# A change to a kernel

A Trainium2 kernel in raw Bass. Each change is traced through the code before it is run; then its result is given, and at the end why.

## The inputs

From the reference program:

~~~python
kernel_name = 'mk_hybrid_d2_jaxref_r8_10b596'
~~~

The reference program's inputs, by name, type and shape:

~~~text
L0_attn_a_x: float32 [1, 2048, 128]
L0_attn_a_W_in: float32 [3072, 128]
L0_attn_a_b_in: float32 [3072]
L0_attn_a_W_out: float32 [128, 1024]
L0_attn_a_b_out: float32 [128]
L0_attn_b_qkv_w: float32 [384, 128]
L0_attn_b_qkv_b: float32 [384]
L0_attn_b_kn_g: float32 [8]
L0_attn_b_kn_b: float32 [8]
L0_attn_b_vn_g: float32 [8]
L0_attn_b_vn_b: float32 [8]
L0_attn_b_temperature: float32 [16, 1, 1]
L0_attn_b_attn_bias: float32 [16, 8, 8]
L0_attn_b_p1_w: float32 [128, 128]
L0_attn_b_p1_b: float32 [128]
L0_attn_b_p2_w: float32 [128, 128]
L0_attn_b_p2_b: float32 [128]
L0_ffn_gate_w1: float32 [128, 128]
L0_ffn_gate_b1: float32 [128]
L0_ffn_gate_w2: float32 [8, 128]
L0_ffn_gate_b2: float32 [8]
L0_ffn_W1: float32 [512, 128]
L0_ffn_b1: float32 [512]
L0_ffn_W2: float32 [128, 512]
L0_ffn_b2: float32 [128]
L0_ffn_TW1: float32 [8, 512, 128]
L0_ffn_Tb1: float32 [8, 512]
L0_ffn_TW2: float32 [8, 128, 512]
L0_ffn_Tb2: float32 [8, 128]
L1_attn_a_Wq: float32 [128, 128]
L1_attn_a_bq: float32 [128]
L1_attn_a_Wk: float32 [128, 128]
L1_attn_a_bk: float32 [128]
L1_attn_a_Wv: float32 [128, 128]
L1_attn_a_bv: float32 [128]
L1_attn_a_Wo: float32 [128, 128]
L1_attn_a_bo: float32 [128]
L1_attn_b_ln_g: float32 [128]
L1_attn_b_ln_b: float32 [128]
L1_attn_b_qkv_w: float32 [384, 128]
L1_attn_b_qkv_b: float32 [384]
L1_attn_b_gate_w: float32 [128, 128]
L1_attn_b_gate_b: float32 [128]
L1_attn_b_proj_w: float32 [128, 128]
L1_attn_b_proj_b: float32 [128]
L1_ffn_W_r: float32 [128, 128]
L1_ffn_W_k: float32 [128, 128]
L1_ffn_W_v: float32 [128, 128]
L1_ffn_mu_r: float32 [128]
L1_ffn_mu_k: float32 [128]
~~~

## The kernel

This version passes the check below. Parts that the changes do not touch are left out, as marked.

~~~python
from contextlib import ExitStack
import numpy as np
import concourse.bass as bass
from concourse import mybir
ALU = mybir.AluOpType
ACT = mybir.ActivationFunctionType
AX_X = mybir.AxisListType.X
F32 = mybir.dt.float32
F32R = mybir.dt.float32r
BF16 = mybir.dt.bfloat16
P = 128
T = 2048
CW = 512
NC = T // CW
NT = T // P
EPS = 1e-5
HEADS = 16
# ... lines 18 to 20 left out
    def sb(self, name, shape, dt=F32):
        return self.stack.enter_context(self.nc.sbuf_tensor(f"{self.prefix}_{name}", shape, dt))
    def ps(self, name, shape, dt=F32):
        return self.stack.enter_context(self.nc.psum_tensor(f"{self.prefix}_{name}", shape, dt))
    def sem(self, name):
        return self.stack.enter_context(self.nc.semaphore(f"{self.prefix}_{name}"))
def chunk(c):
    return slice(c * CW, (c + 1) * CW)
def tile(t):
    return slice(t * P, (t + 1) * P)
# ... lines 31 to 35 left out
def layernorm(nc, norm, const, x, out):
    b = NC * norm.runs
    norm.runs += 1
    with ExitStack() as stack:
# ... lines 40 to 47 left out
        with nc.Block(no_gpsimd_drain=True) as block:
# ... lines 49 to 69 left out
            def _(act):
                def square(c):
                    act.wait_ge(norm.centred, b + c + 1)
                    nc.scalar.activation(sq[:, chunk(c)], cen[:, chunk(c)], ACT.Square).then_inc(norm.squared, 1)
                def root(c):
                    act.wait_ge(norm.var, b + c + 1)
                    nc.scalar.activation(std[:, c], var[:, c, 0:4], ACT.Sqrt, bias=const["eps"][:]).then_inc(norm.std, 1)
                square(0)
                for c in range(1, NC):
                    square(c)
                    root(c - 1)
                root(NC - 1)
            @block.vector
            def _(dve):
# ... lines 84 to 103 left out
                scale(NC - 1)
KD = 64
PAIRS = HEADS * KD // P
MAX_W = 2 * CW
SLOTS = 3
PROBS = 4
# ... lines 110 to 132 stand in the diff
            plan += [item[1] for item in late if item[0] < 0]
            late = [item for item in late if item[0] >= 0]
            due = (kt + 1) * len(ahead) // keys
            if c == 0 or kt < keys - 1:
                plan += ahead[emitted:due]
# ... lines 138 to 143 left out
def attention_a(nc, const, x, n, w_pairs, bias_pairs, value_bias, out_bias, trig):
    plan = pair_schedule()
    fills = [p for p in plan if p[1]]
    fill_no = {p: i for i, p in enumerate(fills)}
    dve_slots = {p: i for i, p in enumerate([p for p in fills if p[1] == "dve"])}
    act_slots = {p: i for i, p in enumerate([p for p in fills if p[1] == "act"])}
# ... lines 150 to 156 stand in the diff
        return max(0, kt - 4 * c) * P
    pool_adds = [k for k in step_no if k[1] % 2 == 0 and (k[1] > 0 or k[0] == 0)]
    dve_adds = [k for k in step_no if k[1] % 2 == 1 and (k[1] > 1 or k[0] == 0)]
    added_no = {k: i for adds in (pool_adds, dve_adds) for i, k in enumerate(adds)}
# ... lines 161 to 169 stand in the diff
        cos, sin = trig[:, 0], trig[:, 1]
        obias = s.sb("out_bias", [P, 1])
        t1 = s.sb("turned", [P, 2, CW])
        t2 = s.sb("straight", [P, 2, CW])
        y = s.sb("rotated", [P, 2, CW])
        q_hi = [s.sb(f"q_hi{h}", [P, T], F32R) for h in range(2)]
        q_lo = [s.sb(f"q_lo{h}", [KD + 1, T], F32R) for h in range(2)]
        k_st = [s.sb(f"k_stack{h}", [P, T], F32R) for h in range(2)]
        k_one = [s.sb(f"k_one{h}", [KD + 1, T], F32R) for h in range(2)]
        v = s.sb("values", [P, NT, P])
        part = s.sb("part_max", [P, NC, 2, 4, 2])
        mx = s.sb("maxima", [P, NC, 2, 4])
        rows = s.sb("max_rows", [8, 2, P], F32R)
        probs = s.sb("probs", [P, PROBS, 2, CW])
# ... lines 184 to 195 stand in the diff
        turned = s.sem("rope_turned")
        rotated = s.sem("rope_rotated")
        hi_done = s.sem("hi_written")
        lo_done = s.sem("lo_written")
        part_done = s.sem("part_max_done")
        max_done = s.sem("max_done")
        row_loaded = s.sem("max_rows_loaded")
        value_done = s.sem("value_products")
        pool_added = s.sem("added_even")
# ... lines 205 to 237 stand in the diff
                            no = fill_no[p]
                            if no >= SLOTS:
                                before = fills[no - SLOTS]
                                if before[1] == "dve":
                                    pe.wait_ge(dve_read, i * ND + dve_slots[before] + 1)
                                else:
                                    pe.wait_ge(act_read, i * NA + act_slots[before] + 1)
                            sl = slot[:, no % SLOTS]
                        if kind == "rope":
                            _, _, which, c = p
                            for b in range(2):
# ... lines 249 to 269 stand in the diff
                                                            start=False, stop=True)
                        elif kind == "turn":
                            c = p[2]
                            pe.wait_ge(max_done, i * NC + c + 1)
                            last = nc.tensor.transpose(sl[0:8, 0, 0:P], mx[:, c].rearrange("p h j -> p (h j)"),
                                                       const["ident"][:])
                        elif kind == "score":
# ... lines 277 to 283 stand in the diff
                            diagonal = kt >= 4 * c
                            for h in range(2):
                                nc.tensor.matmul(sl[:, h, a:], k_st[h][:, tile(kt)], q_hi[h][:, q0:q0 + m],
                                                 start=True, stop=False)
                                last = nc.tensor.matmul(sl[:, h, a:], k_one[h][:, tile(kt)], q_lo[h][:, q0:q0 + m],
                                                        start=False, stop=not diagonal)
                                if diagonal:
                                    last = nc.tensor.matmul(sl[:, h, a:a + P], const["ident_bf"][:], const["mask_k"][:],
                                                            start=False, stop=True)
                        elif kind == "value":
                            _, _, c, kt = p
                            step = step_no[(c, kt)]
                            pe.wait_ge(act_read, i * NA + act_slots[("score", "act", c, kt)] + 1)
                            if kt == 0 and c < 2:
# ... lines 298 to 303 stand in the diff
                                                        probs[:, step % PROBS, h, a:],
                                                        start=(kt == 0), stop=(kt == 4 * c + 3))
                            last.then_inc(value_done, 1)
                        elif kind == "den":
                            c = p[2]
                            pe.wait_ge(pool_added, i * NPA + added_no[(c, 4 * c + 2)] + 1)
                            pe.wait_ge(dve_added, i * NDA + added_no[(c, 4 * c + 3)] + 1)
                            if c == 0:
                                pe.wait_ge(cleared, i + 1)
                            for h in range(2):
                                o = sl[KD * h:KD * h + KD, 0]
                                nc.tensor.matmul(o, const["ones"][:, 0:KD], acc_p[:, c % 2, h], start=True, stop=False)
                                last = nc.tensor.matmul(o, const["ones"][:, 0:KD], acc_d[:, c % 2, h],
# ... lines 317 to 322 stand in the diff
                            last.then_inc(filled, 1)
                    pe.wait_ge(dve_read, (i + 1) * ND)
# ... lines 325 to 344 stand in the diff
                        sl = slot[:, fill_no[p] % SLOTS]
                        if p[0] == "turn":
                            c = p[2]
                            if c >= 2:
                                act.wait_ge(row_loaded, i * NC * 32 + (c - 1) * 32)
                            else:
# ... lines 351 to 366 stand in the diff
                                act.wait_ge(dve_added, i * NDA)
                            a = first(c, kt)
                            nc.scalar.activation(probs[:, step % PROBS, :, a:], sl[:, :, a:], ACT.Exp,
# ... lines 370 to 404 stand in the diff
                        dve.wait_ge(act_read, i * NA + act_slots[("score", "act", c, kt)] + 1)
                        k = added_no[(c, kt)]
                        dve.wait_ge(dve_added, i * NDA + k)
                        a = first(c, kt)
                        src = probs[:, step_no[(c, kt)] % PROBS, :, a:]
                        dst = acc_d[:, c % 2, :, a:]
                        if kt == 1:
                            nc.vector.memset(acc_d[:, c % 2, :, 0:a], 0.0).then_inc(cleared, 1)
# ... lines 413 to 419 stand in the diff
                            nc.vector.tensor_tensor(dst, dst, src, ALU.add).then_inc(dve_added, 1)
                    parts = 0
                    for p in plan:
                        kind = p[0]
                        if kind == "value":
# ... lines 425 to 430 stand in the diff
                        sl = slot[:, no % SLOTS]
                        dve.wait_ge(filled, i * NF + no + 1)
                        if kind == "rope":
                            _, _, which, c = p
                            k = i * NC * 2 + 2 * c + which
                            nc.vector.scalar_tensor_tensor(t1[:, which], sl[:, 1], bias[:, 2 * which + 1:2 * which + 2],
                                                           cos[:, chunk(c)], ALU.add, ALU.mult).then_inc(turned, 1)
                            nc.vector.scalar_tensor_tensor(t2[:, which], sl[:, 0], bias[:, 2 * which:2 * which + 1],
                                                           sin[:, chunk(c)], ALU.add, ALU.mult).then_inc(dve_read, 1)
                            dve.wait_ge(turned, k + 1)
                            dve.wait_ge(dve_read, i * ND + dve_slots[p] + 1)
                            if c:
                                dve.wait_ge(hi_done, i * NC * 8 + (c - 1) * 8 + 4 * which + 4)
# ... lines 444 to 465 stand in the diff
                            c, j = qt // 4, qt % 4
                            keys = min(MAX_W, (qt + 1) * P - g * MAX_W)
                            o = part[:, c, h, j, g:g + 1] if c >= 2 else mx[:, c, h, j:j + 1]
                            nc.vector.tensor_reduce(o, sl.rearrange("p b m -> p (b m)")[:, 0:keys], AX_X,
                                                    ALU.max).then_inc(dve_read, 1)
                            if qt % 4 == 3 and h == 1 and g == qt // 8:
                                dve.wait_ge(dve_read, i * ND + dve_slots[p] + 1)
                                if c >= 2:
# ... lines 474 to 487 stand in the diff
                                                    ALU.add).then_inc(dve_read, 1)
                dve.wait_ge(dve_read, PAIRS * ND)
                nc.vector.tensor_scalar(x[:], x[:], obias[:, 0:1], None, ALU.add).then_inc(x_biased, 1)
HD = P // HEADS
PARTS = 3
TERMS = [(0, 0), (0, 1), (1, 0), (0, 2), (2, 0), (1, 1)]
KROWS = len(TERMS) * HD
PAIRS_H = HEADS // 2
QUADS = HEADS // 4
GROUPS = NT * NC
# ... lines 498 to 504 stand in the diff
        rest = s.sb("rest", [P, 2, T])
        parts = s.sb("parts", [P, 2, PARTS, T], BF16)
        acc = s.ps("acc", [P, 8, CW])
        projected = s.sem("projected")
        full_done = s.sem("full_done")
        hi_done = s.sem("hi_done")
# ... lines 511 to 517 stand in the diff
            @block.tensor
            def _(pe):
                for i, (w, c) in enumerate(items):
                    nc.tensor.matmul(acc[:, i], (wq, wk)[w], n[:, chunk(c)], start=True,
                                     stop=True).then_inc(projected, 1)
                for g in range(4):
                    pe.wait_ge(full_done, g + 1)
                    for j in range(4):
                        last = nc.tensor.matmul(acc[:, g, tile(j)], n[:, tile(4 * g + j)], wv, start=True, stop=True)
                    last.then_inc(projected, 1)
            @block.vector
            def _(dve):
# ... lines 530 to 543 left out
                for g in range(4):
                    dve.wait_ge(projected, 8 + g + 1)
                    nc.vector.tensor_tensor(v[:, 4 * g:4 * g + 4], acc[:, g].rearrange("p (t e) -> p t e", t=4),
                                            bv[:, None, :].broadcast_to([P, 4, P]), ALU.add).then_inc(v_read, 1)
            @block.scalar
            def _(act):
                for i, (w, c) in enumerate(items):
                    act.wait_ge(full_done, i + 1)
                    nc.scalar.activation(parts[:, w, 0, chunk(c)], full[:, w, chunk(c)], ACT.Copy).then_inc(hi_done, 1)
# ... lines 553 to 558 stand in the diff
                for w in range(2):
                    sp.dma_start(scratch[w, 0], parts[:, w, 0]).then_inc(stored, 16)
                sp.wait_ge(mid_done, len(items))
                for w in range(2):
                    sp.dma_start(scratch[w, 1], parts[:, w, 1]).then_inc(stored, 16)
                sp.wait_ge(lo_done, len(items))
                for w in range(2):
                    sp.dma_start(scratch[w, 2], parts[:, w, 2]).then_inc(stored, 16)
                sp.wait_ge(stored, 2 * PARTS * 16)
def stack_parts(nc, q_stack, scratch, k_scratch):
    with ExitStack() as stack:
# ... lines 570 to 573 left out
        with nc.Block(no_gpsimd_drain=True) as block:
            def load(eng, w, dst):
                for t, term in enumerate(TERMS):
                    src = scratch[w, term[w]].rearrange("(pair par d) x -> par d pair x", par=2, d=HD)
                    for par in range(2):
                        r = 64 * par + HD * t
                        eng.dma_start(dst[r:r + HD], src[par]).then_inc(stacked, 16)
            @block.sync
            def _(sp):
                load(sp, 1, k_stack)
                sp.wait_ge(stacked, 2 * len(TERMS) * 16 * 2)
                for par in range(2):
                    sp.dma_start(k_scratch[par], k_stack[64 * par:64 * par + KROWS]).then_inc(stored, 16)
                sp.wait_ge(stored, 32)
            @block.scalar
            def _(act):
                load(act, 0, q_stack)
def softmax_over_heads(nc, const, x, q_stack, v, k_scratch, w_out, b_out):
# ... lines 592 to 598 stand in the diff
        ex = s.sb("exps", [P, 2, HEADS, CW])
        total = s.sb("total", [P, 2, CW])
        rtot = s.sb("r_total", [P, 2, CW])
        slot = s.ps("slot", [P, 2, 2, CW])
# ... lines 603 to 609 stand in the diff
        summed = s.sem("summed")
        logged = s.sem("logged")
# ... lines 612 to 615 left out
        zeroed = s.sem("zeroed")
# ... lines 617 to 620 left out
        BODY = 8
# ... lines 622 to 637 left out
        with nc.Block(no_gpsimd_drain=True) as block:
            @block.sync
# ... lines 640 to 647 stand in the diff
                    for b in range(2):
                        last_step = 8 * i + 4 * b + 3
                        sp.wait_ge(filled, SL * (exp_pass(last_step) + 1))
                        sp.wait_ge(k_loaded[b], 32)
# ... lines 652 to 659 stand in the diff
                                              v[:, bass.ts(kt, 1)].rearrange("p o (j r d) -> p (o j) r d", j=4, r=4)
                                              [:, :, r]).then_inc(v_copied, 1)
                def emit(step, base, phase, turns):
# ... lines 663 to 665 left out
                    gp = (phase - 1) % BODY
                    if gp % 4 == 0:
# ... lines 668 to 674 stand in the diff
                                            rtot[:, gp % 2, None, :].broadcast_to([P, HEADS - DVE_HEADS, CW]),
                                            ALU.mult).then_inc(pool_scaled, 1)
                loop(pool, emit)
            @block.tensor
            def _(pe):
                def scores(phase, first_fill, shifted, between=None):
                    kt_buf, c = (phase % BODY) // 4, phase % 4
                    for j in range(SL):
                        b = j % 2
                        if not (isinstance(first_fill, int) and first_fill + j < 2):
# ... lines 685 to 692 stand in the diff
                                                        start=False, stop=True)
                        last.then_inc(filled, 1)
                        if between and j % 2 == 1:
                            between(j // 2)
                def emit(step, base, phase, turns):
                    if step == 0 and isinstance(base, int) and base == 0:
                        for c in range(NC):
                            last = nc.tensor.matmul(acc[:, c], const["zero_bf"][0:32], q_stack[0:32, 0, chunk(c)],
# ... lines 701 to 738 left out
            def _(act):
# ... lines 740 to 772 left out
                act.wait_ge(zeroed, 1)
                for c in range(NC):
# ... lines 775 to 780 stand in the diff
                    for k, m in enumerate((8, 4, 2, 1)):
                        if k:
                            dve.wait_ge(tree, 4 * g + k)
                        elif not (isinstance(g, int) and g < 2):
                            dve.wait_ge(filled, SL * (exp_pass(g - 2) + 1))
                        o = r[:, 0:m] if m > 1 else mx[:, b:b + 1]
                        nc.vector.tensor_tensor(o, r[:, 0:m], r[:, m:2 * m], ALU.max).then_inc(tree, 1)
# ... lines 788 to 922 left out
        old = s.sb("before", [P, 2, T])
# ... lines 924 to 936 left out
        value = s.sem("value_products")
# ... lines 938 to 941 left out
            def _(pool):
                pool.wait_ge(rested, 1)
                for c in range(NC):
                    for m in range(2):
                        nc.gpsimd.tensor_scalar(old[:, m, chunk(c)], n[:, c * CW:(c + 1) * CW], rest[:, m:m + 1], 0.0,
                                                ALU.mult, ALU.add).then_inc(scaled, 1)
# ... lines 948 to 968 left out
            def _(pe):
                for c in range(NC):
                    for m in range(2):
                        pe.wait_ge(mixed, 2 * c + m + 1)
                        nc.tensor.matmul(ps[:, 4 * m + c], (w["r"], w["k"])[m], xm[:, m, chunk(c)], start=True,
                                         stop=True).then_inc(product, 1)
                for c in range(NC):
                    pe.wait_ge(squared, c + 1)
                    pe.wait_ge(gated, c + 1)
                    nc.tensor.matmul(ps[:, c], w["v"], k2[:, chunk(c)], start=True, stop=True).then_inc(value, 1)
            @block.scalar
            def _(act):
                for c in range(NC):
                    act.wait_ge(product, 2 * c + 1)
                    nc.scalar.activation(r[:, chunk(c)], ps[:, c], ACT.Sigmoid).then_inc(gated, 1)
                    act.wait_ge(product, 2 * c + 2)
                    nc.scalar.activation(k[:, chunk(c)], ps[:, 4 + c], ACT.Relu).then_inc(relu, 1)
# ... lines 986 to 1053 left out
            def _(act):
                for half in range(2):
                    t = slice(HALF * half, HALF * half + HALF)
                    act.wait_ge(step, STEPS * half + 3)
                    nc.scalar.activation(sq[:, t], cen[:, t], ACT.Square).then_inc(squared, 1)
                    act.wait_ge(step, STEPS * half + 4)
                    nc.scalar.activation(std[:, t], var[:, t], ACT.Sqrt, bias=const["eps"][:],
                                         scale=1.0 / HD).then_inc(rooted, 1)
                for c in range(NC):
                    act.wait_ge(p1_ps, c + 1)
                    nc.scalar.activation(h[:, chunk(c)], ps[:, 1 + c], ACT.Gelu, bias=vec["p1_b"]).then_inc(gelu, 1)
# ... lines 1065 to 1165 left out
            def _(act):
                for c in range(NC):
                    act.wait_ge(gate_ps, c + 1)
                    nc.scalar.activation(gate[:, chunk(c)], ps[:, c], ACT.Sigmoid, bias=vec["gate_b"]).then_inc(gated, 1)
                for i, (m, c) in enumerate(items):
                    act.wait_ge(low_done, i + 1)
                    nc.scalar.activation(ex[:, m, chunk(c)], low[:, m, chunk(c)], ACT.Exp).then_inc(ex_done, 1)
            @block.gpsimd
            def _(pool):
                nc.gpsimd.memset(v_ext[:, :, P:2 * P], 1.0).then_inc(ones_in, 1)
# ... lines 1176 to 1207 left out
        k_tile = s.sb("k_tile", [P, 2, P])
        v_pad = s.sb("v_padded", [P, 2, HEADS, 32])
# ... lines 1210 to 1214 left out
        rden = s.sb("r_den", [P, T])
# ... lines 1216 to 1220 left out
        cleared = s.sem("cleared")
# ... lines 1222 to 1362 left out
        self.sem = scope.sem(f"{label}_loaded")
# ... lines 1364 to 1367 left out
            def _(sp):
                for k in self.names:
                    sp.dma_start(self.tiles[k][:], self.dram[k]).then_inc(self.sem, 16)
# ... lines 1371 to 1373 left out
            def _(sp):
                sp.wait_ge(self.sem, 16 * len(self.names))
        return self.tiles
CONST_NAMES = ("mean", "ones", "ident", "eps", "causal", "ident_bf", "neg_ident_bf", "mask_q", "mask_k", "zeros_bf")
def build(nc, dram, out):
    q_part_scratch = nc.dram_tensor("part_scratch", (2, PARTS, P, T), BF16, kind="Internal").ap()
    k_scratch = nc.dram_tensor("k_scratch", (2, KROWS, PAIRS_H, T), BF16, kind="Internal").ap()
    with ExitStack() as stack:
# ... lines 1382 to 1393 left out
            def _(sp):
                sp.dma_start(x[:], dram["x"]).then_inc(x_loaded, 16)
                sp.wait_ge(x_loaded, 16)
            @block.vector
            def _(dve):
                nc.vector.memset(n_pad[:, 0:1], 0.0).then_inc(n_cleared, 1)
                dve.wait_ge(n_cleared, 1)
# ... lines 1401 to 1430 left out
        with ExitStack() as inner:
            si = Scope(nc, inner, "l1a")
            weights = Loads(nc, si, dram, ("hs_w", "hs_vec", "hs_v_b"), "l1a")
            weights.start()
# ... lines 1435 to 1444 stand in the diff
            si = Scope(nc, inner, "l1b")
            weights = Loads(nc, si, dram, ("mix_w", "mix_mu", "la_w", "la_vec", "la_v_b", "la_mask", "la_head_cols",
                                           "la_ones_pad"), "l1b")
            weights.start()
# ... lines 1449 to 1473 left out
            def _(sp):
                sp.dma_start(out, x[:]).then_inc(stored, 16)
                sp.wait_ge(stored, 16)
# ... lines 1477 to 1500 left out
    rows = lambda r: np.broadcast_to(r, (P,) + r.shape)
    cols = lambda *v: np.stack(v, 1)
    weights = lambda *w: np.concatenate([m.T for m in w], 1)
# ... lines 1504 to 1545 left out
def kernel(**inputs):
# ... lines 1547 to 1550 left out
    dram = {k: nc.dram_tensor(f"in_{k}", v.shape, mybir.dt.from_np(v.dtype), kind="ExternalInput").ap()
# ... lines 1552 to 1556 left out
~~~

## The check

Each version is built for the chip and then run in the instruction-level simulator with its race detector on. The run must end, and the outputs must be finite and agree with the reference within bounds. A version can fail by a data race, a semaphore race, a deadlock, NaN or inf, wrong values, a read of memory that it has not written, or a refusal by the build. The simulator fills memory that was never written with NaN and refuses most reads of bytes that still belong to an earlier tile.

## Change 1, to the kernel above

~~~diff
--- before.py
+++ after.py
@@ -110,23 +110,22 @@
 LAG = 2
 PAIR_COLS = 6 * P
 def pair_schedule():
-    plan = [("rope", "dve", w, c) for c in range(NC) for w in range(2)]
-    plan += [("v", "dve", g) for g in range(2)]
-    def maxima(c):
-        return [("max", "dve", h, qt, g) for qt in range(4 * c, 4 * c + 4) for h in range(2)
-                for g in range(qt // 8 + 1)]
-    plan += maxima(0)
-    plan += [("turn", "act", 0)]
+    def needs(c):
+        return ([("rope", "dve", 0, c), ("rope", "dve", 1, c), ("hi", None, 0, c), ("v", "dve", c), ("hi", None, 1, c),
+                 ("lo", None, 0, c), ("lo", None, 1, c)] +
+                [("max", "dve", h, qt, g) for qt in range(4 * c, 4 * c + 4) for h in range(2)
+                 for g in range(qt // 8 + 1)])
+    plan = needs(0) + [("turn", "act", 0)]
     late = []
     for c in range(NC):
         keys = 4 * c + 4
-        ahead = (maxima(c + 1) if c + 1 < NC else [])
+        ahead = (needs(c + 1) if c + 1 < NC else [])
         emitted = 0
         for kt in range(keys):
             plan.append(("score", "act", c, kt))
             late.append([LAG, ("value", None, c, kt)])
             if kt == keys - 1:
-                late.append([LAG + 2, ("den", "dve", c)])
+                late.append([LAG + 2, ("den", "act", c)])
                 late.append([LAG + 5, ("out", "dve", c)])
             for item in late:
                 item[0] -= 1
@@ -150,7 +149,6 @@
     scores = [p for p in plan if p[0] == "score"]
     step_no = {p[2:]: i for i, p in enumerate(scores)}
     NF, ND, NA, NS = len(fills), len(dve_slots), len(act_slots), len(scores)
-    VALUE_FILLS = fill_no[("v", "dve", 1)] + 1
     def width(c, kt):
         return CW - first(c, kt)
     def first(c, kt):
@@ -161,9 +159,10 @@
     for c in range(1, NC):
         added_no[(c, 0)], added_no[(c, 1)] = added_no[(c, 2)], added_no[(c, 3)]
     NPA, NDA = len(pool_adds), len(dve_adds)
+    last_needed = max(dve_slots[("rope", "dve", 1, NC - 1)], dve_slots[("v", "dve", NC - 1)]) + 1
     with ExitStack() as stack:
         s = Scope(nc, stack, "aa")
-        w = s.sb("weights", [P, PAIR_COLS])
+        w = s.sb("weights", [P, 5 * P])
         wo = s.sb("out_weights", [P, P])
         bias = s.sb("bias", [P, 4])
         vbias = s.sb("value_bias", [P, P])
@@ -184,12 +183,13 @@
         acc_p = s.sb("den_even", [P, 2, 2, CW])
         acc_d = s.sb("den_odd", [P, 2, 2, CW])
         zero = s.sb("zero", [P, 2])
+        log_den = s.sb("log_den", [P, CW])
         rden = s.sb("rden", [P, CW])
         yv = s.sb("attended", [P, 2, CW])
         slot = s.ps("slot", [P, SLOTS, 2, CW])
         acc_y = s.ps("acc_y", [P, 2, CW])
         loaded = s.sem("weights_loaded")
-        bias_loaded = s.sem("out_bias_loaded")
+        out_loaded = s.sem("out_weights_and_bias_loaded")
         filled = s.sem("slots_filled")
         dve_read = s.sem("slots_read_dve")
         act_read = s.sem("slots_read_act")
@@ -205,33 +205,43 @@
         dve_added = s.sem("added_odd")
         rden_done = s.sem("rden_done")
         y_done = s.sem("attended_done")
-        prepared = s.sem("ones_prepared")
+        prepared = s.sem("ones_and_zeros_prepared")
         cleared = s.sem("den_odd_cleared")
         x_biased = s.sem("x_biased")
-        zeroed = s.sem("zeroed")
         HI_PER_CHUNK = 8
         hi_rows = {0: slice(0, KD), 1: slice(KD, P)}
         with nc.Block(no_gpsimd_drain=True) as block:
             @block.sync
             def _(sp):
-                sp.dma_start(obias[:], out_bias).then_inc(bias_loaded, 16)
-                with sp.Fori(0, PAIRS) as i:
-                    sp.wait_ge(filled, i * NF)
-                    sp.dma_start(w[:, 0:5 * P], w_pairs[:, bass.ts(i, PAIR_COLS)][:, 0:5 * P]).then_inc(loaded, 16)
-                    sp.dma_start(wo[:], w_pairs[:, bass.ts(i, PAIR_COLS)][:, 5 * P:]).then_inc(loaded, 16)
-                    sp.wait_ge(dve_read, i * ND)
+                sp.dma_start(obias[:], out_bias).then_inc(out_loaded, 16)
+                def load(i):
+                    sp.dma_start(w[:], w_pairs[:, bass.ts(i, PAIR_COLS)][:, 0:5 * P]).then_inc(loaded, 16)
                     sp.dma_start(bias[:], bias_pairs[:, bass.ts(i, 4)]).then_inc(loaded, 16)
                     sp.dma_start(vbias[:], value_bias[:, bass.ts(i, P)]).then_inc(loaded, 16)
-                    for c in range(NC):
-                        sp.wait_ge(act_read, i * NA + act_slots[("turn", "act", c)] + 1)
-                        for h in range(2):
-                            dst = q_lo[h][KD:KD + 1, chunk(c)].rearrange("o (j q) -> o j q", j=4)
-                            sp.dma_start(dst.bitcast(F32), rows[4 * h:4 * h + 4, c % 2, :].bitcast(F32)).then_inc(row_loaded, 16)
+                def load_out(i):
+                    sp.dma_start(wo[:], w_pairs[:, bass.ts(i, PAIR_COLS)][:, 5 * P:]).then_inc(out_loaded, 16)
+                def max_rows(i, c):
+                    sp.wait_ge(act_read, i * NA + act_slots[("turn", "act", c)] + 1)
+                    for h in range(2):
+                        dst = q_lo[h][KD:KD + 1, chunk(c)].rearrange("o (j q) -> o j q", j=4)
+                        sp.dma_start(dst.bitcast(F32), rows[4 * h:4 * h + 4, c % 2, :].bitcast(F32)).then_inc(row_loaded, 16)
+                load(0)
+                load_out(0)
+                with sp.Fori(0, PAIRS - 1) as i:
+                    for c in range(NC - 1):
+                        max_rows(i, c)
+                    sp.wait_ge(dve_read, i * ND + last_needed)
+                    load(i + 1)
+                    max_rows(i, NC - 1)
+                    sp.wait_ge(filled, i * NF + fill_no[("out", "dve", NC - 1)] + 1)
+                    load_out(i + 1)
+                for c in range(NC):
+                    max_rows(PAIRS - 1, c)
             @block.tensor
             def _(pe):
-                pe.wait_ge(prepared, 2)
+                pe.wait_ge(prepared, 3)
                 with pe.Fori(0, PAIRS) as i:
-                    pe.wait_ge(loaded, (i + 1) * 64)
+                    pe.wait_ge(loaded, (i + 1) * 48)
                     for p in plan:
                         kind = p[0]
                         if p[1]:
@@ -249,21 +259,21 @@
                                 last = nc.tensor.matmul(sl[:, b], w[:, tile(2 * which + b)], n[:, chunk(c)],
                                                         start=True, stop=True)
                         elif kind == "v":
-                            g = p[2]
-                            for j in range(8):
-                                last = nc.tensor.matmul(sl[:, j // 4, tile(j % 4)], n[:, tile(8 * g + j)],
+                            c = p[2]
+                            for j in range(4):
+                                last = nc.tensor.matmul(sl[:, 0, tile(j)], n[:, tile(4 * c + j)],
                                                         w[:, tile(4)], start=True, stop=True)
                         elif kind == "max":
                             _, _, h, qt, g = p
                             if h == 0 and g == 0 and qt % 4 == 0:
                                 pe.wait_ge(hi_done, i * NC * HI_PER_CHUNK + (qt // 4 + 1) * HI_PER_CHUNK)
-                            r = hi_rows[h]
+                                pe.wait_ge(lo_done, i * NC * 4 + (qt // 4 + 1) * 4)
                             keys = min(MAX_W, (qt + 1) * P - g * MAX_W)
                             for b in range((keys + CW - 1) // CW):
                                 m = min(CW, keys - b * CW)
                                 k0 = g * MAX_W + b * CW
                                 diagonal = k0 + m == (qt + 1) * P
-                                last = nc.tensor.matmul(sl[:, b, 0:m], q_hi[h][r, tile(qt)], k_st[h][r, k0:k0 + m],
+                                last = nc.tensor.matmul(sl[:, b, 0:m], q_hi[h][:, tile(qt)], k_st[h][:, k0:k0 + m],
                                                         start=True, stop=not diagonal)
                                 if diagonal:
                                     last = nc.tensor.matmul(sl[:, b, m - P:m], const["ident_bf"][:], const["mask_q"][:],
@@ -277,7 +287,6 @@
                             _, _, c, kt = p
                             if kt == 0:
                                 pe.wait_ge(row_loaded, i * NC * 32 + (c + 1) * 32)
-                                pe.wait_ge(lo_done, i * NC * 4 + (c + 1) * 4)
                             a = first(c, kt)
                             q0 = c * CW + a
                             m = CW - a
@@ -298,6 +307,8 @@
                                 pe.wait_ge(y_done, i * NC)
                             elif kt == 0:
                                 pe.wait_ge(y_done, i * NC + c - 1)
+                            if kt == 4 * c:
+                                pe.wait_ge(dve_read, i * ND + dve_slots[("v", "dve", c)] + 1)
                             a = first(c, kt)
                             for h in range(2):
                                 last = nc.tensor.matmul(acc_y[KD * h:KD * h + KD, c % 2, a:], v[:, kt, KD * h:KD * h + KD],
@@ -317,6 +328,8 @@
                                                         start=False, stop=True)
                         elif kind == "out":
                             c = p[2]
+                            if c == 0:
+                                pe.wait_ge(out_loaded, 16 + (i + 1) * 16)
                             pe.wait_ge(y_done, i * NC + c + 1)
                             last = nc.tensor.matmul(sl[:, 0], wo[:], yv[:, c % 2], start=True, stop=True)
                         if p[1]:
@@ -325,20 +338,20 @@
                     pe.wait_ge(act_read, (i + 1) * NA)
             @block.scalar
             def _(act):
+                nc.scalar.preload_act_table_set("natural_log_exp_and_others")
                 with act.Fori(0, PAIRS) as i:
-                    for c in range(NC):
-                        for which in range(2):
-                            b = which
+                    for p in plan:
+                        if p[0] == "hi":
+                            _, _, which, c = p
                             act.wait_ge(rotated, i * NC * 2 + 2 * c + which + 1)
                             for h in range(2):
-                                src = y[KD * h:KD * h + KD, b]
+                                src = y[KD * h:KD * h + KD, which]
                                 if which == 0:
                                     outs = (q_hi[h][0:KD, chunk(c)], q_hi[h][KD:P, chunk(c)])
                                 else:
                                     outs = (k_st[h][hi_rows[h], chunk(c)], k_one[h][0:KD, chunk(c)])
                                 for o in outs:
                                     nc.scalar.activation(o, src, ACT.Copy).then_inc(hi_done, 1)
-                    for p in fills:
                         if p[1] != "act":
                             continue
                         act.wait_ge(filled, i * NF + fill_no[p] + 1)
@@ -351,16 +364,23 @@
                                 act.wait_ge(row_loaded, i * NC * 32)
                             nc.scalar.activation(rows[:, c % 2], sl[0:8, 0, 0:P], ACT.Copy,
                                                  scale=-1.0).then_inc(act_read, 1)
+                        elif p[0] == "den":
+                            c = p[2]
+                            nc.scalar.activation(log_den[:], sl[:, 0], ACT.Ln).then_inc(act_read, 1)
+                            act.wait_ge(act_read, i * NA + act_slots[p] + 1)
+                            act.wait_ge(y_done, i * NC + c)
+                            nc.scalar.activation(rden[:], log_den[:], ACT.Exp, scale=-1.0).then_inc(rden_done, 1)
                         else:
                             _, _, c, kt = p
                             step = step_no[(c, kt)]
                             old = scores[step - PROBS][2:] if step >= PROBS else None
                             if old:
                                 act.wait_ge(value_done, i * NS + step - PROBS + 1)
+                                old_add = old if old in pool_adds or old in dve_adds else (old[0], old[1] + 2)
                                 if old[1] % 2 == 0:
-                                    act.wait_ge(pool_added, i * NPA + added_no[old] + 1)
+                                    act.wait_ge(pool_added, i * NPA + added_no[old_add] + 1)
                                 else:
-                                    act.wait_ge(dve_added, i * NDA + added_no[old] + 1)
+                                    act.wait_ge(dve_added, i * NDA + added_no[old_add] + 1)
                             elif step == 0:
                                 act.wait_ge(value_done, i * NS)
                                 act.wait_ge(pool_added, i * NPA)
@@ -370,35 +390,56 @@
                                                  scale=1.0 / 8.0).then_inc(act_read, 1)
             @block.gpsimd
             def _(pool):
-                nc.gpsimd.memset(zero[:], 0.0).then_inc(zeroed, 1)
-                pool.wait_ge(zeroed, 1)
+                nc.gpsimd.memset(zero[:], 0.0).then_inc(prepared, 1)
+                pool.wait_ge(prepared, 3)
+                def add(i, c, kt, los):
+                    k = added_no[(c, kt)]
+                    pool.wait_ge(lo_done, i * NC * 4 + los)
+                    pool.wait_ge(act_read, i * NA + act_slots[("score", "act", c, kt)] + 1)
+                    if k:
+                        pool.wait_ge(pool_added, i * NPA + k)
+                    a = first(c, kt)
+                    src = probs[:, step_no[(c, kt)] % PROBS, :, a:]
+                    dst = acc_p[:, c % 2, :, a:]
+                    if kt == 2 and c >= 2:
+                        pool.wait_ge(filled, i * NF + fill_no[("den", "act", c - 2)] + 1)
+                    elif k == 0:
+                        pool.wait_ge(filled, i * NF)
+                    if kt == 0:
+                        nc.gpsimd.tensor_tensor(dst, src, zero[:, :, None].broadcast_to([P, 2, CW]),
+                                                ALU.add).then_inc(pool_added, 1)
+                    elif kt == 2 and c >= 1:
+                        nc.gpsimd.tensor_tensor(dst, probs[:, step_no[(c, 0)] % PROBS], src,
+                                                ALU.add).then_inc(pool_added, 1)
+                    else:
+                        nc.gpsimd.tensor_tensor(dst, dst, src, ALU.add).then_inc(pool_added, 1)
                 with pool.Fori(0, PAIRS) as i:
-                    for k, (c, kt) in enumerate(pool_adds):
-                        pool.wait_ge(act_read, i * NA + act_slots[("score", "act", c, kt)] + 1)
-                        if k:
-                            pool.wait_ge(pool_added, i * NPA + k)
-                        a = first(c, kt)
-                        src = probs[:, step_no[(c, kt)] % PROBS, :, a:]
-                        dst = acc_p[:, c % 2, :, a:]
-                        if kt == 2 and c >= 2:
-                            pool.wait_ge(filled, i * NF + fill_no[("den", "dve", c - 2)] + 1)
-                        elif k == 0:
-                            pool.wait_ge(filled, i * NF)
-                        if kt == 0:
-                            nc.gpsimd.tensor_tensor(dst, src, zero[:, :, None].broadcast_to([P, 2, CW]),
-                                                    ALU.add).then_inc(pool_added, 1)
-                        elif kt == 2 and c >= 1:
-                            nc.gpsimd.tensor_tensor(dst, probs[:, step_no[(c, 0)] % PROBS], src,
-                                                    ALU.add).then_inc(pool_added, 1)
-                        else:
-                            nc.gpsimd.tensor_tensor(dst, dst, src, ALU.add).then_inc(pool_added, 1)
+                    los = adds = 0
+                    for p in plan:
+                        if p[0] == "value" and p[2:] in pool_adds:
+                            add(i, *p[2:], los)
+                            adds += 1
+                        elif p[0] == "lo":
+                            _, _, which, c = p
+                            pool.wait_ge(pool_added, i * NPA + adds)
+                            for h in range(2):
+                                pool.wait_ge(lo_done, i * NC * 4 + los)
+                                los += 1
+                                pool.wait_ge(hi_done, i * NC * 8 + c * 8 + 4 * which + 2 * h + 2)
+                                if which == 0:
+                                    r = slice(KD * h, KD * h + KD)
+                                    src_hi, o = q_hi[h][r, chunk(c)], q_lo[h][0:KD, chunk(c)]
+                                else:
+                                    src_hi, o = k_st[h][hi_rows[h], chunk(c)], k_st[h][hi_rows[1 - h], chunk(c)]
+                                nc.gpsimd.tensor_tensor(o, y[KD * h:KD * h + KD, which], src_hi.bitcast(F32),
+                                                        ALU.subtract).then_inc(lo_done, 1)
             @block.vector
             def _(dve):
                 for h in range(2):
                     nc.vector.memset(k_one[h][KD:KD + 1, :].bitcast(F32), 1.0).then_inc(prepared, 1)
-                dve.wait_ge(bias_loaded, 16)
+                dve.wait_ge(out_loaded, 32)
                 with dve.Fori(0, PAIRS) as i:
-                    dve.wait_ge(loaded, (i + 1) * 64)
+                    dve.wait_ge(loaded, (i + 1) * 48)
                     def add(c, kt):
                         if kt == 1 and c > 0:
                             return
@@ -413,7 +454,7 @@
                             nc.vector.tensor_copy(dst, src).then_inc(dve_added, 1)
                         elif kt == 3 and c > 0:
                             if c >= 2:
-                                dve.wait_ge(filled, i * NF + fill_no[("den", "dve", c - 2)] + 1)
+                                dve.wait_ge(filled, i * NF + fill_no[("den", "act", c - 2)] + 1)
                             nc.vector.tensor_tensor(dst, probs[:, step_no[(c, 1)] % PROBS], src,
                                                     ALU.add).then_inc(dve_added, 1)
                         else:
@@ -425,6 +466,12 @@
                             if p[3] % 2 == 1:
                                 add(p[2], p[3])
                             continue
+                        if kind == "den":
+                            c = p[2]
+                            dve.wait_ge(rden_done, i * NC + c + 1)
+                            dve.wait_ge(value_done, i * NS + step_no[(c, 4 * c + 3)] + 1)
+                            nc.vector.tensor_tensor(yv[:, c % 2], acc_y[:, c % 2], rden[:],
+                                                    ALU.mult).then_inc(y_done, 1)
                         if p[1] != "dve":
                             continue
                         no = fill_no[p]
@@ -444,22 +491,10 @@
                                 dve.wait_ge(lo_done, i * NC * 4 + (c - 1) * 4 + 2 * which + 2)
                             nc.vector.tensor_tensor(y[:, which], t1[:, which], t2[:, which],
                                                     ALU.add).then_inc(rotated, 1)
-                            dve.wait_ge(rotated, k + 1)
-                            for h in range(2):
-                                dve.wait_ge(hi_done, i * NC * 8 + c * 8 + 4 * which + 2 * h + 2)
-                                if which == 0:
-                                    r = slice(KD * h, KD * h + KD)
-                                    src_hi, o = q_hi[h][r, chunk(c)], q_lo[h][0:KD, chunk(c)]
-                                else:
-                                    r = hi_rows[h]
-                                    src_hi, o = k_st[h][r, chunk(c)], k_st[h][hi_rows[1 - h], chunk(c)]
-                                nc.vector.tensor_tensor(o, y[KD * h:KD * h + KD, which], src_hi.bitcast(F32),
-                                                        ALU.subtract).then_inc(lo_done, 1)
                         elif kind == "v":
-                            g = p[2]
-                            nc.vector.tensor_tensor(v[:, 8 * g:8 * g + 8],
-                                                    sl.rearrange("p b (t e) -> p (b t) e", e=P),
-                                                    vbias[:, None, :].broadcast_to([P, 8, P]),
+                            c = p[2]
+                            nc.vector.tensor_tensor(v[:, 4 * c:4 * c + 4], sl[:, 0].rearrange("p (t e) -> p t e", e=P),
+                                                    vbias[:, None, :].broadcast_to([P, 4, P]),
                                                     ALU.add).then_inc(dve_read, 1)
                         elif kind == "max":
                             _, _, h, qt, g = p
@@ -474,14 +509,6 @@
                                     nc.vector.tensor_reduce(mx[:, c], part[:, c], AX_X, ALU.max).then_inc(max_done, 1)
                                 else:
                                     dve.sem_inc(max_done, 1)
-                        elif kind == "den":
-                            c = p[2]
-                            dve.wait_ge(y_done, i * NC + c)
-                            nc.vector.reciprocal(rden[:], sl[:, 0]).then_inc(dve_read, 1)
-                            dve.wait_ge(dve_read, i * ND + dve_slots[p] + 1)
-                            dve.wait_ge(value_done, i * NS + step_no[(c, 4 * c + 3)] + 1)
-                            nc.vector.tensor_tensor(yv[:, c % 2], acc_y[:, c % 2], rden[:],
-                                                    ALU.mult).then_inc(y_done, 1)
                         elif kind == "out":
                             c = p[2]
                             nc.vector.tensor_tensor(x[:, chunk(c)], sl[:, 0], x[:, chunk(c)],
@@ -498,7 +525,7 @@
 DVE_HEADS = 10
 def head_at(pos):
     return pos // 4 + 4 * (pos % 4)
-def project_narrow(nc, n, wq, wk, wv, bq, bk, bv, v, scratch):
+def project_narrow(nc, n, wq, wk, wv, bq, bk, bv, v, q_stack, scratch):
     with ExitStack() as stack:
         s = Scope(nc, stack, "ph")
         full = s.sb("full", [P, 2, T])
@@ -511,7 +538,7 @@
         rest_done = s.sem("rest_done")
         mid_done = s.sem("mid_done")
         lo_done = s.sem("lo_done")
-        v_read = s.sem("v_read")
+        v_read = s.sem("v_read_q_stack_cleared")
         stored = s.sem("parts_stored")
         items = [(w, c) for c in range(NC) for w in range(2)]
         with nc.Block(no_gpsimd_drain=True) as block:
@@ -553,6 +580,10 @@
                 for i, (w, c) in enumerate(items):
                     act.wait_ge(rest_done, i + 1)
                     nc.scalar.activation(parts[:, w, 1, chunk(c)], rest[:, w, chunk(c)], ACT.Copy).then_inc(mid_done, 1)
+            @block.gpsimd
+            def _(pool):
+                nc.gpsimd.memset(q_stack[:], 0.0).then_inc(v_read, 1)
+                pool.wait_ge(v_read, 5)
             @block.sync
             def _(sp):
                 sp.wait_ge(hi_done, len(items))
@@ -592,7 +623,7 @@
     scale = float(1.0 / np.sqrt(np.float32(HD)))
     with ExitStack() as stack:
         s = Scope(nc, stack, "hs")
-        kt_stack = s.sb("k_tile", [112, 2, PAIRS_H, P], BF16)
+        kt_stack = s.sb("k_tile", [P, 2, HEADS, P], BF16)
         v_pad = s.sb("v_padded", [P, 2, HEADS, 32])
         rounded = s.sb("rounded", [P, 2, HEADS, CW], BF16)
         mx = s.sb("maxima", [P, 2, CW], BF16)
@@ -603,7 +634,7 @@
         acc = s.ps("attended", [P, NC, CW])
         k_loaded = [s.sem(f"k_loaded{b}") for b in range(2)]
         v_copied = s.sem("v_copied")
-        v_cleared = s.sem("v_cleared")
+        cleared = s.sem("v_and_k_cleared")
         filled = s.sem("slots_filled")
         read = s.sem("slots_read")
         tree = s.sem("max_tree")
@@ -640,8 +671,10 @@
             def _(sp):
                 def load(kt, buf):
                     for par in range(2):
-                        sp.dma_start(kt_stack[64 * par:64 * par + KROWS, buf], k_scratch[par][:, :, bass.ts(kt, P)])\
+                        sp.dma_start(kt_stack[64 * par:64 * par + KROWS, buf].rearrange("r (pair two) k -> r pair two k", two=2)
+                                     [:, :, par], k_scratch[par][:, :, bass.ts(kt, P)])\
                             .then_inc(k_loaded[buf], 16)
+                sp.wait_ge(cleared, 2)
                 load(0, 0)
                 load(1, 1)
                 with sp.Fori(0, NT // 2 - 1) as i:
@@ -652,8 +685,8 @@
                         load(2 * i + 2 + b, b)
             @block.gpsimd
             def _(pool):
-                nc.gpsimd.memset(v_pad[:], 0.0).then_inc(v_cleared, 1)
-                pool.wait_ge(v_cleared, 1)
+                nc.gpsimd.memset(v_pad[:], 0.0).then_inc(cleared, 1)
+                pool.wait_ge(cleared, 2)
                 def stage_values(kt, buf):
                     for r in range(QUADS):
                         nc.gpsimd.tensor_copy(v_pad[:, buf, 4 * r:4 * r + 4, HD * r:HD * r + HD],
@@ -668,7 +701,7 @@
                         kt = 2 * turns + (step - 1) // 4
                         if not (isinstance(g, int) and g < 8):
                             pool.wait_ge(accumulated, g - 4)
-                        pool.wait_ge(v_cleared, 1)
+                        pool.wait_ge(cleared, 2)
                         stage_values(kt, gp // 4)
                     pool.wait_ge(inverted, g + 1)
                     nc.gpsimd.tensor_tensor(ex[:, gp % 2, DVE_HEADS:], ex[:, gp % 2, DVE_HEADS:],
@@ -685,8 +718,7 @@
                             pe.wait_ge(read, first_fill + j - 1)
                         for e in range(2):
                             h = head_at(2 * j + e)
-                            r = slice(64 * (h % 2), 64 * (h % 2) + KROWS)
-                            last = nc.tensor.matmul(slot[:, b, e], kt_stack[r, kt_buf, h // 2], q_stack[r, h // 2, chunk(c)],
+                            last = nc.tensor.matmul(slot[:, b, e], kt_stack[:, kt_buf, h], q_stack[:, h // 2, chunk(c)],
                                                     start=True, stop=not shifted)
                             if shifted:
                                 last = nc.tensor.matmul(slot[:, b, e], const["neg_ident_bf"][:], mx[:, phase % 2],
@@ -775,6 +807,7 @@
                     nc.scalar.activation(ex[:, 0, c], acc[:, c], ACT.Copy).then_inc(out_copied, 1)
             @block.vector
             def _(dve):
+                nc.vector.memset(kt_stack[:], 0.0).then_inc(cleared, 1)
                 def maxima(g, b, first_read):
                     dve.wait_ge(read, first_read)
                     r = rounded[:, b]
@@ -1435,10 +1468,10 @@
             layernorm(nc, norm, c, x, n)
             w = weights.finish()
             hw, hv = w["hs_w"], w["hs_vec"]
-            q_stack = si.sb("q_stack", [64 + KROWS, PAIRS_H, T], BF16)
+            q_stack = si.sb("q_stack", [P, PAIRS_H, T], BF16)
             v = si.sb("values", [P, NT, P])
             project_narrow(nc, n, hw[:, 0:P], hw[:, P:2 * P], hw[:, 2 * P:3 * P], hv[:, 0:1], hv[:, 1:2], w["hs_v_b"],
-                           v, q_part_scratch)
+                           v, q_stack, q_part_scratch)
             stack_parts(nc, q_stack, q_part_scratch, k_scratch)
             softmax_over_heads(nc, c, x, q_stack, v, k_scratch, hw[:, 3 * P:4 * P], hv[:, 2:3])
         with ExitStack() as inner:
~~~

### Trace

1. The hunks, in order.
- `pair_schedule`: `needs(c)` emits rope, hi, v, lo and max per chunk; den becomes an ACT fill.
- `VALUE_FILLS` goes, `last_needed` arrives; `w` shrinks to 5*P columns, `log_den` is added, and `out_loaded` replaces `bias_loaded`.
- SP: loads move to the end of the previous pair. `loaded` steps by 48 and `prepared` totals 3.
- PE: v is four matmuls per chunk, max contracts 128 rows, and waits on `lo_done`, `dve_read` and `out_loaded` are added or moved.
- ACT: hi copies follow the plan, and den becomes Ln then Exp.
- Pool: takes the lo subtractions. DVE: loses them and the reciprocal.
- Narrow phase: `q_stack` has 128 rows cleared by Pool; `kt_stack` is [P, 2, 16, P], cleared by DVE; score matmuls contract 128 rows.

2. Plan order. `needs(0)` gives rope0, rope1, hi0, v0, hi1, lo0, lo1 and eight max fills. For c=0, `ahead` has 15 items and `due` is 3, 7, 11, 15. After score (0,0) come rope0, rope1 and hi0 of chunk 1; after score (0,1) come v, hi1, lo0 and lo1. PE, ACT, Pool and DVE each walk this plan and skip foreign kinds. "hi" and "lo" carry None, so PE takes no slot and reaches no `last.then_inc(filled, 1)`.

3. Can ACT wait on an add that stands later in the plan? A value item follows the score two keys later. Score (1,4) reuses step (1,0), and `old_add` is (1,2), whose value item follows score (1,4). Pool reaches that add needing only score (1,2) and los before score (1,4). Score (1,5) needs DVE's add (1,3), placed after score (1,5). Earlier DVE fills need only PE, and PE can fill score (1,5) without its Exp having run. Neither makes a cycle.

4. `lo_done` and `hi_done` counts. One `which` gives 4 hi increments and 2 lo increments, so a chunk gives 8 and 4. Pool for c=0, which=1, h=1 waits for hi 0+4+2+2 = 8. PE for max chunk 0 waits for 8 and 4, for chunk 3 for 32 and 16. Pool's `los` is 0..3 in chunk 0 and ends at 16 = NC*4. All agree.

5. Is `y` overwritten early? For c>0, DVE waits for `hi_done` (c-1)*8+4*which+4 and `lo_done` (c-1)*4+2*which+2, both readers. For c=0 of pair i+1 there is no such wait. DVE has by then read the max fills of chunk 3, which PE issued after `lo_done` i*16+16. That closes it.

6. The removed `dve.wait_ge(rotated, k + 1)`: can `t1` be rewritten under the add? ACT hi waits for `rotated`, PE max for `hi_done`, and DVE waits for that chunk's max fills before the next rope. The chain orders the rewrite.

7. Max over 128 rows: both halves of `q_hi[h]` hold q high, and `k_st[h]` holds k high and k low in its halves. The product is q_hi*(k_hi+k_lo), the score's leading term. All rows are written before the two PE waits pass.

8. Values: `v[:, 4c:4c+4]` comes from `sl[:, 0]`, 4*128 columns, one bank. PE at kt == 4*c waits for that v read. Later kt in the chunk are in the same group, and earlier kt were covered by earlier chunks.

9. Den. Ln increments `act_read` once, matching NA; ND no longer counts den. Exp waits for `y_done` i*NC+c, so the previous `rden` has been read. Is `log_den` rewritten while Exp reads it? Out(c) waits for `y_done` c+1, which follows `rden_done`, and precedes den(c+1) in PE order; `filled` orders ACT's next Ln. DVE's product waits for `rden_done` and the last value product. Exp(-Ln(d)) is 1/d for positive d. The Trainium skill puts exp and ln in `natural_log_exp_and_others`, and cheap functions such as copy in every set.

10. Accumulators. Pool (c,2) for c>=2 waits for the den fill of c-2; across pairs k == 0 waits for i*NF. DVE reaches the next pair after `rden_done` of chunk 3, itself after that den fill. PSUM stays at 6 slot banks plus 2.

11. DMA counts. `load(0)` gives 48, and PE and DVE wait for (i+1)*48. `load(i+1)` follows `last_needed`, the v read of chunk 3, after the last rope in plan order, so `w`, `bias` and `vbias` have been read. `loaded` has no earlier DMA in flight, as PE waited for it. `out_loaded`: bias 16 plus `load_out(0)` 16 = 32, which DVE waits for and PE at i=0. Pair 1 gives 48 = 16+2*16. `wo` reloads only after out(3) filled. SP covers pairs 0..PAIRS-2 in the loop and the last one's rows after it. `max_rows(i, 2)` precedes the `last_needed` wait, and turn 2 needs no next load. `prepared`: two DVE memsets and one Pool memset make 3.

12. New Pool operands: `y` and `src_hi` are both SBUF and start at KD*h, and the output is SBUF. For h=1, `q_lo[1][0:KD]` starts at partition 0, a shift of 64; the k case shifts too. Is this legal on Pool? The Trainium skill says each core works on its native 16 partitions for tensor_tensor and does not discuss a shifted output or a float32r output. This stays a residual risk with no printed line showing a failure.

13. Narrow phase. Pool's memset and four v reads make `v_read` 5, which Pool waits for before the block ends, so `stack_parts` writes rows 0-47 and 64-111 over zeros. `kt_stack` index h = 2*pair+par is filled at rows 64*par..+47 and is zero elsewhere, so `q_stack[:, h // 2]` rows of the other parity multiply zero. `cleared` reaches 2 from Pool and DVE; SP waits for 2 before `load(0, 0)`. PE reads after `k_loaded`. The view [48, 8, 128] matches the source. No printed wait uses a smaller value of either semaphore.

14. Space: attention gains 2048-512 = 1536 bytes, the narrow phase 4096 bytes. Its large tiles (exps 64 KiB, rounded 32, q_stack 32, the rest about 30) leave room; the full total cannot be formed.

15. No fault follows from the printed lines. The riskiest new access is Pool's lo subtraction sharing `y`, `q_lo` and `k_st` with DVE, ACT and PE. It is closed by `pe.wait_ge(lo_done, i * NC * 4 + (qt // 4 + 1) * 4)` and DVE's `lo_done` wait. The forecast is a pass, with the partition shift on Pool as the main doubt.

Verdict before the run: it passes the check (chance of passing: 77 in 100).

### Result

The version passed the check.

## Why change 1 passed

A near version failed with a data race:

~~~text
RaceCondition: Serialization hazard (Pool instruction with Q7 core 0 reading SBUF partitions 64-79 then Pool instruction with Q7 core 4 reading SBUF partitions 64-79): the earlier instruction is Pool instruction #14 and engine Pool is only synchronized with Pool instructions through #10 when the current instruction issues; two Q7 cores both reading, or both writing, the same 16 SBUF partitions at the same time can corrupt data and hang the Pool engine (seen on trn2 hardware). Make the Pool engine wait for the earlier instruction's completion before it issues the current one.
Earlier instruction:
[cut]
~~~

From that version to this one (the hunks that bear on the fault; 13 others are left out):

~~~diff
--- before.py
+++ after.py
@@ -394,8 +391,9 @@
             @block.gpsimd
             def _(pool):
-                nc.gpsimd.memset(zero[:], 0.0).then_inc(zeroed, 1)
-                pool.wait_ge(zeroed, 1)
-                def add(i, c, kt):
+                nc.gpsimd.memset(zero[:], 0.0).then_inc(prepared, 1)
+                pool.wait_ge(prepared, 3)
+                def add(i, c, kt, los):
                     k = added_no[(c, kt)]
+                    pool.wait_ge(lo_done, i * NC * 4 + los)
                     pool.wait_ge(act_read, i * NA + act_slots[("score", "act", c, kt)] + 1)
                     if k:
@@ -417,10 +415,15 @@
                         nc.gpsimd.tensor_tensor(dst, dst, src, ALU.add).then_inc(pool_added, 1)
                 with pool.Fori(0, PAIRS) as i:
+                    los = adds = 0
                     for p in plan:
                         if p[0] == "value" and p[2:] in pool_adds:
-                            add(i, *p[2:])
+                            add(i, *p[2:], los)
+                            adds += 1
                         elif p[0] == "lo":
                             _, _, which, c = p
+                            pool.wait_ge(pool_added, i * NPA + adds)
                             for h in range(2):
+                                pool.wait_ge(lo_done, i * NC * 4 + los)
+                                los += 1
                                 pool.wait_ge(hi_done, i * NC * 8 + c * 8 + 4 * which + 2 * h + 2)
                                 if which == 0:
~~~

Moving the lo subtractions to Pool puts instructions with different start partitions on one queue. Q7 cores count from an operand's start. At h=1, `y[KD * h:KD * h + KD, which]` starts at 64, so core 0 reads 64-79. A full-height add starts at 0, so core 4 reads them. Program order does not separate the cores, as the Trainium skill's GPSIMD page says; the message supplies the read-read rule.

Chunk 1's four subtractions follow score (0,1), and add (0,0) follows score (0,2). That add's `act_read` wait implies chunk 0's subtractions, through PE's `lo_done` wait before the maxima, but not chunk 1's. The message has Pool synchronized through #10 and #14 pending: four instructions, matching those. The pair is likely chunk 1's last subtraction and add (0,0).

The passing version adds `pool.wait_ge(lo_done, i * NC * 4 + los)` in `add`. `pool.wait_ge(pool_added, i * NPA + adds)` guards the reverse turn, and the `lo_done` wait before each subtraction serializes those. Before the change, Pool's loop held only full-height adds, chained by `pool_added`, and the subtractions ran on DVE.

Which of these waits are each needed alone: not run.

On a chip. No chip run of this version is shown, and a pass in the simulator leaves that open.

The trace in hindsight. The forecast was right. Steps 3 to 5, 9, 11 and 13 carried it by tracing the cross-engine handoffs, but no step tested two Pool instructions against each other. Step 12 saw the 64-partition shift only as an operand-legality doubt, and step 15 named PE and DVE waits as what closes the Pool access; step 4 counted `los`, but no step said that the Pool-side `lo_done` and `pool_added` waits keep two Pool instructions apart.

Step 3 is false in "Earlier DVE fills need only PE": a rope with c>0 also waits for `hi_done` from ACT and `lo_done` from Pool. Those producers stand earlier in the plan, so its conclusion holds.

The build and simulator accepted the shifted output and the space, settling those doubts for the check only. Step 14 itself said that the full total could not be formed.

To carry over. When work with operands starting at partition 64 joins full-height work on the Pool queue, work out which Q7 core touches each 16 partitions in neighbouring instructions.
